# A change to a kernel

A Trainium2 kernel in Tile for eight cores. Each change is traced through the code before it is run; then its result is given, and at the end why.

## The inputs

From the reference program:

~~~python
kernel_name = 'mk_prb_d2_jaxref_r8_5742ad'
~~~

The reference program's inputs, by name, type and shape, before any split over the cores:

~~~text
L0_attn_X: bfloat16 [2, 1024, 512]
L0_attn_Wq: bfloat16 [512, 512]
L0_attn_Wk: bfloat16 [512, 128]
L0_attn_Wv: bfloat16 [512, 128]
L0_attn_Wo: bfloat16 [512, 512]
L0_ffn_W: bfloat16 [512, 512]
L0_ffn_bias: bfloat16 [512]
L0_ffn_A: bfloat16 [16, 16, 512]
L0_ffn_Bf: bfloat16 [16, 512, 16]
L0_ffn_coeffs: bfloat16 [16]
L0_ffn_scales: bfloat16 [16]
L1_attn_bv_q: bfloat16 [4, 128]
L1_attn_bv_k: bfloat16 [4, 128]
L1_attn_bv_v: bfloat16 [4, 128]
L1_ffn_router_w: bfloat16 [512, 16]
L1_ffn_router_b: bfloat16 [16]
L1_ffn_router_bias: bfloat16 [16]
L1_ffn_ew1: bfloat16 [16, 512, 128]
L1_ffn_eb1: bfloat16 [16, 128]
L1_ffn_ew2: bfloat16 [16, 512, 128]
L1_ffn_eb2: bfloat16 [16, 128]
L1_ffn_ew3: bfloat16 [16, 128, 512]
L1_ffn_eb3: bfloat16 [16, 512]
L1_ffn_sw1: bfloat16 [512, 256]
L1_ffn_sb1: bfloat16 [256]
L1_ffn_sw2: bfloat16 [512, 256]
L1_ffn_sb2: bfloat16 [256]
L1_ffn_sw3: bfloat16 [256, 512]
L1_ffn_sb3: bfloat16 [512]
~~~

## The kernel

This version passes the check below. Parts that the changes do not touch are left out, as marked.

~~~python
from contextlib import ExitStack
import ml_dtypes
import numpy as np
import concourse.bass as bass
from concourse import mybir
F32 = mybir.dt.float32
BF16 = mybir.dt.bfloat16
I32 = mybir.dt.int32
ALU = mybir.AluOpType
ACTF = mybir.ActivationFunctionType
AX = mybir.AxisListType
GROUPS = [list(range(8))]
NEG = -1.0e30
SHIFT = 300.0
def input_shard_spec():
    eight = ("core_a", "core_b", "hbm")
    return {"L0_ffn_W": (eight, None), "L0_ffn_Bf": (None, eight, None)}
def _tables():
    j = np.arange(64)
    inv = 1.0 / 10000.0 ** (np.arange(8, dtype=np.float32) / 8)
    rope = np.zeros((8, 2, 128, 32), np.float32)
    small = np.zeros((8, 2, 128, 16), np.float32)
    diag = np.zeros((8, 128, 32), np.float32)
    p = np.arange(128)
    for r in range(8):
        for g in range(2):
            t = np.concatenate([8 * (j + 64 * g) + r] * 2)
            bt = p // 64
            ang = t[:, None].astype(np.float32) * inv[None, :]
            rope[r, g, :, 0:8] = np.cos(ang)
            rope[r, g, :, 8:16] = np.cos(ang)
            rope[r, g, :, 16:24] = -np.sin(ang)
            rope[r, g, :, 24:32] = np.sin(ang)
            key = np.tile(np.arange(8), 2)
            bk = np.repeat(np.arange(2), 8)
            ok = (key[None, :] <= t[:, None]) & (bk[None, :] == bt[:, None])
            small[r, g] = np.where(ok, 0.0, NEG)
        kk = 8 * (p % 16) + p // 16
        qq = 8 * np.arange(16) + r
        ok = kk[:, None] <= qq[None, :]
        diag[r, :, 0:16] = np.where(ok, 3.0e38, 0.0)
        diag[r, :, 16:32] = np.where(ok, 1.0, 0.0)
    ident = np.eye(128, dtype=np.float32)
    er = np.zeros((16, 256), np.float32)
    for e in range(16):
        er[e, e * 16 : e * 16 + 16] = 1.0
    bones = np.zeros((128, 2, 128), np.float32)
    for r in range(2):
        bones[r, r, :] = 1.0
    iota = (16.0 - np.arange(16, dtype=np.float32))[None, :]
    bf = ml_dtypes.bfloat16
    masks = np.concatenate([small[:, 0], small[:, 1], diag], axis=2)
    return (
        np.ascontiguousarray(rope.transpose(0, 2, 1, 3)).reshape(8, 128, 64),
        masks.astype(bf),
        ident.astype(bf),
        er,
        bones.reshape(128, 256).astype(bf),
        iota,
    )
def kernel(tc, ins, outs):
    nc = tc.nc
    out = outs[0]
    pe, dve, act, pool, sp = nc.tensor, nc.vector, nc.scalar, nc.gpsimd, nc.sync
    tabs = [nc.inline_tensor(a, name=f"tab{i}") for i, a in enumerate(_tables())]
    rope_t, mask_t, ident_t, er_t, bones_t, iota_t = tabs
    ET = mybir.EngineType
    with ExitStack() as ctx:
        cst = ctx.enter_context(tc.tile_pool(name="cst", bufs=1))
        wk = ctx.enter_context(tc.tile_pool(name="wk", bufs=2))
        pp = ctx.enter_context(tc.tile_pool(name="pp", bufs=5))
        psS = ctx.enter_context(tc.tile_pool(name="psS", bufs=2, space=bass.MemoryType.PSUM))
        psM = ctx.enter_context(tc.tile_pool(name="psM", bufs=2, space=bass.MemoryType.PSUM))
        psO = ctx.enter_context(tc.tile_pool(name="psO", bufs=1, space=bass.MemoryType.PSUM))
        psY = ctx.enter_context(tc.tile_pool(name="psY", bufs=1, space=bass.MemoryType.PSUM))
        ctx.enter_context(tc.manual_schedule(engines={ET.PE, ET.DVE, ET.Activation, ET.SP, ET.Pool}))
        pid = nc.sync.partition_id()
        def sb(shape, dt, name, tag=None, bufs=1):
            return cst.tile(shape, dt, name=name, tag=tag or name, bufs=bufs)
        early = tc.tile_pool(name="early", bufs=1)
        ea = early.__enter__()
        late = []
        def eb(shape, dt, name, tag=None, bufs=1):
            return ea.tile(shape, dt, name=name, tag=tag or name, bufs=bufs)
        def lb(shape, dt, name, tag=None, bufs=1):
            if not late:
                early.__exit__(None, None, None)
                late.append(ctx.enter_context(tc.tile_pool(name="late", bufs=1, reuse_waits="tile")))
            return late[0].tile(shape, dt, name=name, tag=tag or name, bufs=bufs)
        def mtile(shape, dt):
            return psM.tile(shape, dt, name="m", tag="m")
        heavy = []
        def load(out_ap, in_ap, depth=None):
            ins_ = sp.dma_start(out=out_ap, in_=in_ap)
            if depth:
                if len(heavy) >= depth:
                    tc.add_manual_dep(
                        ins_.ins, heavy[-depth].ins.name,
                        mybir.DependencyInfo(mybir.DependencyClass.Sync, mybir.DependencyReason.DATA), reason="queue depth")
                heavy.append(ins_)
            return ins_
        xq = [eb([128, 512], BF16, f"xq{g}") for g in range(2)]
        xr = ins["L0_attn_X"][:, :, :].rearrange("b (i r) d -> r b i d", r=8)
        ident = sb([128, 128], BF16, "ident")
# ... lines 105 to 109 left out
        def load_x(g):
            for b in range(2):
                sp.dma_start(
                    out=xq[g][64 * b : 64 * b + 64, :], in_=xr[bass.ds(pid, 1), b, 64 * g : 64 * g + 64, :].rearrange("o i d -> (o i) d"))
# ... lines 114 to 118 left out
        sp.dma_start(out=wq[:], in_=ins["L0_attn_Wq"][:, :].rearrange("(p k) n -> p k n", k=4))
        sp.dma_start(out=rope[:], in_=rope_t[bass.ds(pid, 1), :, :].rearrange("o p f -> (o p) f"))
        sp.dma_start(out=maskb[:], in_=mask_t[bass.ds(pid, 1), :, :].rearrange("o p f -> (o p) f"))
        qs = [eb([128, 2, 4, 4, 32], BF16, f"qs{g}") for g in range(2)]
        ks = [eb([128, 8, 32], BF16, f"ks{g}") for g in range(2)]
        vp = [sb([128, 2, 4, 8, 32], BF16, f"vp{g}") for g in range(2)]
# ... lines 125 to 127 left out
        b3 = sb([32, 512], BF16, "b3")
        ones = sb([128, 1], BF16, "ones")
        gm = [sb([128, 8], F32, f"gm{g}") for g in range(2)]
        gt = [sb([128, 32], BF16, f"gt{g}") for g in range(2)]
        pool.memset(nhalf[:], -0.5)
        half = sb([128, 1], BF16, "half")
        pool.memset(half[:], 0.5)
        def clear_kq(g):
            dve.memset(ks[g][:], 0.0)
            dve.memset(ks[g][:, :, 16:17], 1.0)
            dve.memset(qs[g][:], 0.0)
        def clear_v(g, eng):
            eng.memset(vp[g][:], 0.0)
            eng.memset(vp[g][:, :, :, :, 16:17], 1.0)
        clear_kq(0)
        kz = eb([128, 2, 4, 16], BF16, "kz")
        wz = sb([128, 512], BF16, "wz")
        dve.memset(wz[:], 0.0)
        def warm(n):
            wp = psS.tile([128, 2, 512], F32, name="S", tag="S")
            for i in range(n):
                pe.matmul(wp[:, i % 2, :], wz[:, 0:128], wz[:], start=True, stop=True, skip_group_check=True)
        def dm(n, place="Y"):
            wp = (psY if place == "Y" else psO).tile([128, 512], F32, name="dm", tag=place)
            for i in range(n):
                pe.matmul(wp[:], wz[:, 0:128], wz[:], start=True, stop=True, skip_group_check=True)
        warm(14)
        dve.memset(kz[:], 0.0)
        clear_v(0, dve)
        clear_kq(1)
        pool.memset(ones[:], 1.0)
        for g in range(2):
            pool.memset(gm[g][:], -3.0e38)
            pool.memset(gt[g][:], 0.0)
            pool.memset(gt[g][:, 16:17], 1.0)
        pool.memset(ones1[:], 1.0)
        pool.memset(btile[:], 0.0)
        pool.memset(b3[:], 0.0)
        pool.tensor_tensor(out=idhalf[:], in0=ident[:], in1=half[:].to_broadcast([128, 128]), op=ALU.mult)
# ... lines 167 to 172 left out
        kr = [sb([128, 2, 2, 4, 8, 16], BF16, f"kr{g}") for g in range(2)]
        qT0 = [eb([128, 2, 4, 128], BF16, f"qT0{g}") for g in range(2)]
        qT = [sb([128, 2, 4, 128], BF16, f"qT{g}") for g in range(2)]
# ... lines 176 to 178 left out
        def ln_bn(x_ap, name):
            st = wk.tile([128, 6], F32, name=name + "_st")
            dve.bn_stats(out=st[:], in_=x_ap)
            return st
        def ln_rs(st, name):
            mv = wk.tile([128, 2], F32, name=name + "_mv")
            dve.bn_aggr(out=mv[:], in_=st[:])
            ve = wk.tile([128, 1], F32, name=name + "_ve")
            dve.tensor_scalar(out=ve[:], in0=mv[:, 1:2], scalar1=1e-5, scalar2=None, op0=ALU.add)
            rs = wk.tile([128, 1], F32, name=name + "_rs")
            pool.tensor_tensor(out=rs[:], in0=ve[:], in1=nhalf[:], op=ALU.pow)
            return mv, rs
        def ln_stats(x_ap, name):
            return ln_rs(ln_bn(x_ap, name), name)
        def ln_apply(x_ap, out_ap, mv, rs):
            dve.tensor_scalar(out=out_ap, in0=x_ap, scalar1=mv[:, 0:1], scalar2=rs[:], op0=ALU.subtract, op1=ALU.mult)
        def xn_transpose(g):
            tp = mtile([128, 4, 128], BF16)
            xv = xn[g][:].rearrange("p (c k) -> p k c", k=4)
            for c in range(4):
                pe.transpose(tp[:, c, :], xv[:, c, :], ident[:])
            act.copy(out=xnT[g][:], in_=tp[:])
        def do_rope(src, n, g, outs4, name, hold=None):
            cosA = rope[:, 32 * g : 32 * g + 16]
            sinA = rope[:, 32 * g + 16 : 32 * g + 32]
            t1 = ea.tile([128, n, 16], F32, name=name + "_t1", tag="rt1", bufs=2)
            t2 = ea.tile([128, n, 16], F32, name=name + "_t2", tag="rt2", bufs=2)
# ... lines 206 to 213 left out
        def kv_proj(g):
            kv = mtile([128, 2, 128], F32)
            for n in range(2):
                for c in range(4):
                    pe.matmul(kv[:, n, :], xnT[g][:, c, :], wkv[:, n, c, :], start=(c == 0), stop=(c == 3))
            return kv
        def k_rope(g, kv):
            def fin(t1, t2):
                dve.tensor_tensor(out=ks[g][:, :, 0:16], in0=t1[:], in1=t2[:], op=ALU.add)
            do_rope(kv[:, 0, :], 8, g, fin, "rk")
            act.copy(out=vown[g][:], in_=kv[:, 1, :])
        def k_transpose(g):
            tp = mtile([128, 2, 128], BF16)
            for h in range(2):
                pe.transpose(tp[:, h, :], ks[g][:, 4 * h : 4 * h + 4, :].rearrange("p k d -> p (k d)"), ident[:])
            act.copy(out=kown[g][:], in_=tp[:])
        def kv_gather(g):
            with tc.collective(replica_groups=GROUPS, shared_outs=[kg[g][:], vg[g][:]], sems=2) as cc:
                i1 = cc.remote_dma_broadcast_einops(
                    kg[g][:].rearrange("p r h i -> p r (h i)"), kown[g][:].rearrange("p h i -> p (h i)"),
                    remote_sem=cc.sems[0], repeat="R p f -> S p R f")
                i2 = cc.remote_dma_broadcast_einops(
                    vg[g][:], vown[g][:], remote_sem=cc.sems[1], repeat="R (k r) f -> S (R r) k f", sizes={"r": 16})
                cc.wait_inc(cc.sems[0], i1, acquire=[kg[g][:]])
                cc.wait_inc(cc.sems[1], i2, acquire=[vg[g][:]])
        def k_unpack(g, b, hs=(0, 1)):
            for h in hs:
                dve.tensor_copy(
                    out=kr[g][:, b, h].rearrange("p k r i -> p r k i"),
                    in_=kg[g][:, :, h, 64 * b : 64 * b + 64].rearrange("p r (k i) -> p r k i", k=4))
        def v_unpack(g):
            dve.tensor_copy(
                out=vp[g][:, :, :, :, 0:16].rearrange("p b k h d -> p (b k) h d"),
                in_=vg[g][:].rearrange("p k (h d) -> p k h d", d=16))
        def q_transpose(g, dst, h, eng):
            tp = mtile([128, 4, 128], BF16)
            for gg in range(4):
                pe.transpose(tp[:, gg, :], qs[g][:, h, gg, :, :].rearrange("p s d -> p (s d)"), ident[:])
            if eng is act:
                act.copy(out=dst[:, h], in_=tp[:])
            else:
                dve.tensor_copy(out=dst[:, h], in_=tp[:])
        def q_proj(g):
            qp = (psO, psY)[g].tile([128, 512], F32, name="qp", tag="OY"[g])
            for c in range(4):
                pe.matmul(qp[:], xnT[g][:, c, :], wq[:, c, :], start=(c == 0), stop=(c == 3))
            return qp
        def q_rope(g, qp, hold=None):
            def fin(t1, t2):
                for h in range(2):
                    o4 = qs[g][:, h, :, :, 0:16].rearrange("p g s d -> p s g d")
                    a4 = t1[:, 16 * h : 16 * h + 16, :].rearrange("p (s g) d -> p s g d", s=4)
                    b4 = t2[:, 16 * h : 16 * h + 16, :].rearrange("p (s g) d -> p s g d", s=4)
                    dve.tensor_tensor(out=o4, in0=a4, in1=b4, op=ALU.add)
            do_rope(qp[:], 32, g, fin, "rq", hold)
        def first_keys():
            for s in range(4):
                rows = slice(32 * s, 32 * s + 32)
                dve.tensor_copy(
                    out=kz[rows, :, s, :].rearrange("p h (b r) -> p h b r", b=2),
                    in_=kg[0][rows, :, :, :].rearrange("p r h (b i) -> p h b r i", b=2)[:, :, :, :, 0])
        def shift_scores(g):
            S = mtile([128, 8, 64], F32)
            pe.matmul(
                S[:].rearrange("p a (s k) -> p (a s) k", s=4), ident[:],
                maskb[:, 16 * g : 16 * g + 16].unsqueeze(1).to_broadcast([128, 32, 16]),
                start=True, stop=False, skip_group_check=True)
            for hg in range(8):
                pe.matmul(
                    S[:, hg, :], qT0[g][:, hg // 4, hg % 4, :], kz[:, hg // 4].rearrange("p s k -> p (s k)"),
                    start=False, stop=True, skip_group_check=True)
            return S
        def shift_write(g, h, S):
            hs = slice(4 * h, 4 * h + 4)
            dve.tensor_reduce(
                out=cmax[g][:, hs], in_=S[:, hs].rearrange("p a (s k) -> p a s k", s=4), axis=AX.X, op=ALU.max)
            dve.tensor_scalar(
                out=qs[g][:, h, :, :, 16], in0=cmax[g][:, hs], scalar1=SHIFT, scalar2=-1.0, op0=ALU.add, op1=ALU.mult)
# ... lines 292 to 308 left out
        def ffn_a():
            wps = mtile([128, 2], F32)
            for c in range(2):
                pe.matmul(wps[:, c : c + 1], er[:, c * 128 : (c + 1) * 128], cwf[:], start=True, stop=True)
            dve.tensor_copy(out=wer[:], in_=wps[:])
        def ffn_b():
            tpb = mtile([128, 2, 64], BF16)
            for c in range(2):
                pe.transpose(tpb[:, c, :], bfs[:, 8 * c : 8 * c + 8, :].rearrange("o e r -> o (e r)"), ident[0:64, 0:64])
            for c in range(2):
                dve.tensor_scalar(out=bft[:, c, :], in0=tpb[:, c, :], scalar1=wer[:, c : c + 1], scalar2=None, op0=ALU.mult)
        wfh = []
        def ffn_c(half):
# ... lines 322 to 333 left out
            with tc.collective(replica_groups=GROUPS, shared_outs=[wfg[:]], sems=1) as cc:
                i1 = cc.remote_dma_broadcast_einops(
                    wfg[:].rearrange("p r d o -> p r (d o)"), wfo[:].rearrange("p d o -> p (d o)"),
                    remote_sem=cc.sems[0], repeat="R p f -> S p R f")
                cc.wait_inc(cc.sems[0], i1, acquire=[wfg[:]])
        def ffn_x(g, half):
            fp = mtile([128, 256], F32)
            cs = slice(256 * half, 256 * half + 256)
            for c in range(4):
                pe.matmul(fp[:].rearrange("p (r o) -> p r o", r=4), xnT[g][:, c, :], wfg[:, 4 * half : 4 * half + 4, c, :], start=(c == 0), stop=(c == 3))
            dve.tensor_tensor(out=xF[g][:, cs], in0=fp[:], in1=xF[g][:, cs], op=ALU.add)
# ... lines 345 to 387 left out
        sp.dma_start(out=gate_u[:], in_=kg[1][0:1, 7, 0, 0:16])
        D = 4
        wo = sb([128, 4, 512], BF16, "wo")
# ... lines 391 to 394 left out
        for n, nm in enumerate(("q", "k", "v")):
# ... lines 396 to 409 left out
        for n, nm in enumerate(("sw1", "sw2")):
# ... lines 411 to 415 left out
        for ep in range(8):
# ... lines 417 to 426 left out
        def bind_0():
            dve.scalar_tensor_tensor(
                out=ab[:], in0=bvT[:].rearrange("p n h -> p (n h)"), scalar=-1.0, in1=bvT[:].rearrange("p n h -> p (n h)"), op0=ALU.mult, op1=ALU.max)
        def bind_a():
            ap_ = mtile([128, 12], F32)
            pe.matmul(ap_[:], onesq[:], ab[:], start=True, stop=True)
            dve.tensor_copy(out=al[:].rearrange("p n h -> p (n h)"), in_=ap_[:])
            sg = eb([128, 2, 4], F32, "sg")
            dve.tensor_scalar(out=sg[:], in0=bvT[:, 0:2, :], scalar1=0.0, scalar2=2.0, op0=ALU.is_ge, op1=ALU.mult)
            dve.tensor_scalar(out=sg[:], in0=sg[:], scalar1=-1.0, scalar2=None, op0=ALU.add)
            qk2 = eb([128, 4], F32, "qk2")
            cst_scale = float(128.0**-0.5 * 4.0 * 0.5 / (128.0 * 128.0))
            dve.tensor_tensor(out=qk[:], in0=sg[:, 0, :], in1=sg[:, 1, :], op=ALU.mult)
            dve.tensor_tensor(out=qk2[:], in0=al[:, 0, :], in1=al[:, 1, :], op=ALU.mult)
            dve.scalar_tensor_tensor(out=qk[:], in0=qk[:], scalar=cst_scale, in1=qk2[:], op0=ALU.mult, op1=ALU.mult)
        def bind_b():
            sgv = eb([128, 512], F32, "sgv")
            dve.tensor_scalar(out=sgv[:], in0=bvB[:], scalar1=0.0, scalar2=2.0, op0=ALU.is_ge, op1=ALU.mult)
            alv = eb([128, 4], F32, "alv")
            dve.tensor_scalar(out=alv[:], in0=al[:, 2, :], scalar1=0.5 / 128.0, scalar2=None, op0=ALU.mult)
            dve.scalar_tensor_tensor(
                out=vbB[:], in0=sgv[:].rearrange("p (h d) -> p h d", h=4), scalar=-1.0,
                in1=alv[:].unsqueeze(2).to_broadcast([128, 4, 128]), op0=ALU.add, op1=ALU.mult)
        mD = maskb[:, 32:48]
# ... lines 451 to 454 left out
        oT = {}
        def q0w(G, k):
            q0 = 16 * (k - 4 * G) if k >= 4 * G else 0
            return q0, 64 - q0
        def offsets(u):
            offs = [0]
            for b, h, k in u["items"]:
                offs.append(offs[-1] + 4 * q0w(u["G"], k)[1])
            return offs
        def unit_s(u):
            G, sp2 = u["G"], u["sp2"]
            offs = offsets(u)
            S = psS.tile([128, 2, 512], F32, name="S", tag="S")
# ... lines 468 to 477 left out
            P = pp.tile([128, 2, 512], BF16, name=tag, tag=tag, bufs=2 if u["shared"] else 5)
# ... lines 479 to 491 left out
        def pair_pv(pair, bsel, last=False):
            G = pair[0]["G"]
            offs = offsets(pair[0])
            O = Ot[(G, bsel)]
            first = True
            for n, (b, h, k) in enumerate(pair[0]["items"]):
# ... lines 498 to 500 left out
                for u in pair:
                    P = Pt[id(u)]
                    for s2 in range(2):
# ... lines 504 to 508 left out
                        if first:
                            tc.add_manual_dep(
# ... lines 511 to 513 left out
        def o_copy(G, b):
            if G not in oT:
                oT[G] = sb([128, 2, 4, 2, 64], BF16, f"oT{G}")
            dve.tensor_copy(out=oT[G][:, :, :, b, :], in_=Ot[(G, b)][:])
        def norm_steps(G):
            hold = {}
            def ntile(shape, dt):
                if G == 0:
                    return mtile(shape, dt)
                return psS.tile(shape, dt, name="Sn", tag="S")
            def a():
                tp = ntile([128, 2, 4, 128], BF16)
                for h in range(2):
                    for g in range(4):
                        pe.transpose(tp[:, h, g, :], oT[G][:, h, g].rearrange("p b i -> p (b i)"), ident[:])
                t5 = tp[:].rearrange("p h g (s d) -> p (h g) s d", s=4)
                rd = wk.tile([128, 8, 4], F32, name="rd")
                dve.reciprocal(out=rd[:], in_=t5[:, :, :, 16])
                On = wk.tile([128, 512], BF16, name="On", bufs=1)
                for h in range(2):
                    dve.tensor_tensor(
                        out=On[:, 256 * h : 256 * h + 256].rearrange("p (s g d) -> p g s d", s=4, g=4), in0=t5[:, 4 * h : 4 * h + 4, :, 0:16],
                        in1=rd[:, 4 * h : 4 * h + 4].unsqueeze(3).to_broadcast([128, 4, 4, 16]), op=ALU.mult)
                hold["On"] = On
            def t():
                onT = wk.tile([128, 4, 128], BF16, name="onT", bufs=1)
                tq = ntile([128, 4, 128], BF16)
                for c in range(4):
                    pe.transpose(tq[:, c, :], hold["On"][:, c * 128 : (c + 1) * 128], ident[:])
                dve.tensor_copy(out=onT[:], in_=tq[:])
                hold["t"] = onT
            def p(half):
                cs = slice(256 * half, 256 * half + 256)
                if G == 0:
                    px = mtile([128, 256], F32)
                else:
                    if half == 0:
                        hold["px"] = ntile([128, 2, 512], F32)
                    px = hold["px"][:, half, 0:256]
                for c in range(4):
                    pe.matmul(px if G else px[:], hold["t"][:, c, :], wo[:, c, cs], start=(c == 0), stop=(c == 3))
                if half == 0:
                    hold["st"] = wk.tile([128, 2, 6], F32, name="ln1_st")
                dve.tensor_tensor(out=x1[G][:, cs], in0=px if G else px[:], in1=xF[G][:, cs], op=ALU.add)
                dve.bn_stats(out=hold["st"][:, half, :], in_=x1[G][:, cs])
            return dict(a=a, t=t, p0=lambda: p(0), p1=lambda: p(1), hold=hold)
        k1r, v1g, p1h = {}, {}, []
        def layer1_steps(G):
            hd = {}
            if G == 0:
                p1h.append(lb([128, 8, 2, 4, 64], BF16, "p1"))
            p1 = p1h[0]
            def ln():
                hd["st"] = ln_rs(L[G]["hold"]["st"], "ln1")
            def ap():
                xn1 = wk.tile([128, 512], BF16, name="xn1")
                ln_apply(x1[G][:], xn1[:], *hd["st"])
                hd["xn1"] = xn1
            def trp():
                x1P = lb([128, 4, 128], BF16, f"x1P_{G}")
                tp = mtile([128, 4, 128], BF16)
                xv = hd["xn1"][:].rearrange("p (c k) -> p k c", k=4)
                for c in range(4):
                    pe.transpose(tp[:, c, :], xv[:, c, :], ident[:])
                dve.tensor_copy(out=x1P[:], in_=tp[:])
                hd["x1P"] = x1P
            def tr():
                xn1 = hd["xn1"]
                x1T = lb([128, 4, 128], BF16, f"x1T_{G}")
                tp = mtile([128, 4, 128], BF16)
                for c in range(4):
                    pe.transpose(tp[:, c, :], xn1[:, c * 128 : (c + 1) * 128], ident[:])
                act.copy(out=x1T[:], in_=tp[:])
                v1 = lb([128, 512], BF16, f"v1_{G}")
                dve.tensor_tensor(out=v1[:], in0=xn1[:], in1=vbB[:].rearrange("p h d -> p (h d)"), op=ALU.mult)
                hd["v1"] = v1
                hd["x1T"] = x1T
                k1g = lb([128, 8, 4, 128], BF16, f"k1g_{G}", "kA", 1)
                v1g[G] = lb([128, 8, 512], BF16, f"v1g_{G}")
                hd["k1g"] = k1g
                v1 = hd["v1"]
                with tc.collective(replica_groups=GROUPS, shared_outs=[k1g[:], v1g[G][:]], sems=2) as cc:
                    i1 = cc.remote_dma_broadcast_einops(
                        k1g[:].rearrange("p r h i -> p r (h i)"), x1T[:].rearrange("p h i -> p (h i)"),
                        remote_sem=cc.sems[0], repeat="R p f -> S p R f")
                    i2 = cc.remote_dma_broadcast_einops(
                        v1g[G][:], v1[:], remote_sem=cc.sems[1], repeat="R (k r) f -> S (R r) k f", sizes={"r": 16})
                    cc.wait_inc(cc.sems[0], i1, acquire=[k1g[:]])
                    cc.wait_inc(cc.sems[1], i2, acquire=[v1g[G][:]])
            def q1_scale():
                q1T = lb([128, 4, 128], BF16, f"q1T_{G}")
                hd["q1T"] = q1T
                for h in range(4):
                    dve.tensor_scalar(out=q1T[:, h, :], in0=hd["x1T"][:, h, :], scalar1=qk[:, h : h + 1], scalar2=None, op0=ALU.mult)
            def unpack(h, eng):
                if h == 0:
                    k1r[G] = lb([128, 4, 2, 4, 8, 16], BF16, f"k1r_{G}")
                k1g = hd["k1g"]
                for b in range(2):
                    o = k1r[G][:, h, b].rearrange("p k r i -> p r k i")
                    i = k1g[:, :, h, 64 * b : 64 * b + 64].rearrange("p r (k i) -> p r k i", k=4)
                    if eng is act:
                        act.copy(out=o, in_=i)
                    else:
                        eng.tensor_copy(out=o, in_=i)
            def router_a():
                lg = mtile([128, 16], F32)
                for c in range(4):
                    pe.matmul(lg[:], hd["x1P"][:, c, :], rw[:, c, :], start=(c == 0), stop=False)
                pe.matmul(lg[:], ident[:], rbB[:, 0, :], start=False, stop=True)
                mx = wk.tile([128, 1], F32, name="mx")
                dve.tensor_reduce(out=mx[:], in_=lg[:], axis=AX.X, op=ALU.max, negate=True)
                ex = wk.tile([128, 16], F32, name="ex")
                sm = wk.tile([128, 1], F32, name="sm")
                act.activation(out=ex[:], in_=lg[:], func=ACTF.Exp, bias=mx[:], accum_out=sm[:])
                hd["ex"], hd["sm"] = ex, sm
            def router_b():
                rs = wk.tile([128, 1], F32, name="rsm")
                dve.reciprocal(out=rs[:], in_=hd["sm"][:])
                sc = wk.tile([128, 16], F32, name="sc")
                dve.scalar_tensor_tensor(out=sc[:], in0=hd["ex"][:], scalar=rs[:], in1=rbB[:, 1, :], op0=ALU.mult, op1=ALU.add)
                dve.tensor_reduce(out=gm[G][:, 0:4], in_=sc[:].rearrange("p (g e) -> p g e", g=4), axis=AX.X, op=ALU.max)
                g8 = wk.tile([128, 8], F32, name="g8")
                dve.max(out=g8[:], in_=gm[G][:])
                pen = wk.tile([128, 4], F32, name="pen")
                dve.tensor_scalar(out=pen[:], in0=gm[G][:, 0:4], scalar1=g8[:, 1:2], scalar2=NEG, op0=ALU.is_lt, op1=ALU.mult)
                mk = wk.tile([128, 16], F32, name="mk")
# ... lines 641 to 643 left out
                e8 = wk.tile([128, 8], F32, name="e8")
                dve.max(out=e8[:], in_=mk[:])
                sel = wk.tile([128, 16], BF16, name="sel")
# ... lines 647 to 649 left out
            def slots_a():
                cp = mtile([1, 16], F32)
                pe.matmul(cp[:], ones[:], hd["sel"][:], start=True, stop=True)
                key = sb([1, 16], F32, f"key{G}")
                dve.scalar_tensor_tensor(out=key[:], in0=cp[:], scalar=0.5, in1=iota[:], op0=ALU.is_gt, op1=ALU.mult)
                v8 = wk.tile([1, 8], F32, name="v8")
                dve.max(out=v8[:], in_=key[:])
                ix = sb([1, 8], mybir.dt.uint32, f"ix{G}")
                dve.max_index(out=ix[:], in_max=v8[:], in_values=key[:])
                hd["ix"], hd["key"], hd["v8"] = ix, key, v8
                hd["e"] = {}
            def slots_b():
                more = sb([1, 1], I32, f"more{G}")
                dve.tensor_scalar(out=more[:], in0=hd["v8"][0:1, 7:8], scalar1=0.5, scalar2=None, op0=ALU.is_gt)
                hd["more"] = more
            def load_slots(base):
                ix = hd["ix"] if base == 0 else hd["ix2"]
                _, vals = nc.values_load_multi_w_load_instructions(
                    ix[0:1, :], engines=[ET.PE], min_val=0, max_val=15,
                    skip_runtime_bounds_check_because="position found by max_index in a row of 16")
                hd["e"][base] = list(vals)
            def gates(base):
                es = hd["e"][base]
                gp = mtile([128, 8], F32)
                for j in range(8):
                    pe.matmul(gp[:, j : j + 1], idhalf[:], gt[G][:, bass.ds(es[j], 1)], start=(j == 0), stop=True, skip_group_check=True)
                gs = wk.tile([128, 8], F32, name="gs", tag=f"gs{base}", bufs=1)
                dve.tensor_copy(out=gs[:], in_=gp[:])
                hd[("gs", base)] = gs
            def yinit():
                tg = mtile([32, 128], BF16)
                pe.transpose(tg[:], gt[G][:], ident[:])
                gT = wk.tile([32, 128], BF16, name="gT")
                dve.tensor_copy(out=gT[:], in_=tg[:])
                hd["gT"] = gT
            def yinit2():
                yw = 512 // len(hd["Y"])
                for j, Y in enumerate(hd["Y"]):
                    pe.matmul(Y[:], hd["gT"][:], b3[:, j * yw : j * yw + yw], start=False, stop=False, skip_group_check=True)
            def moe_p(base, ep, e):
                if e == 0:
                    if G == 1 and (base is None or (base == 0 and ep % 2)):
                        p = psS.tile([128, 2, 512], F32, name="S", tag="S")[:, 0, :].rearrange("p (n e i) -> p n e i", e=2, n=2)
# ... lines 693 to 710 left out
            def moe_t(base, ep):
                th = wk.tile([128, 2, 128], BF16, name="th", tag=f"moth{base or 0}", bufs=1 if base == 8 else 2)
                act.activation(out=th[:], in_=hd[("p", base, ep)][:, 0], func=ACTF.Tanh, scale=0.5)
                hd[("th", base, ep)] = th
            def moe_v(base, ep):
                p, th = hd[("p", base, ep)], hd[("th", base, ep)]
                u = wk.tile([128, 2, 128], BF16, name="u", tag=f"mou{base or 0}", bufs=1 if base == 8 else 2)
                dve.scalar_tensor_tensor(out=u[:], in0=th[:], scalar=1.0, in1=p[:, 0], op0=ALU.add, op1=ALU.mult)
                v = wk.tile([128, 2, 128], BF16, name="v", tag=f"mov{base or 0}", bufs=1 if base == 8 else 3)
# ... lines 720 to 727 left out
            def moe_h(base, ep, eng):
                tp = mtile([128, 2, 128], BF16)
                for e in range(2):
                    pe.transpose(tp[:, e, :], hd[("v", base, ep)][:, e, :], ident[:])
                hT = wk.tile([128, 2, 128], BF16, name="hT", tag=f"mohT{base or 0}", bufs=1 if base == 8 else 3)
                if eng is act:
                    act.copy(out=hT[:], in_=tp[:])
                else:
                    dve.tensor_copy(out=hT[:], in_=tp[:])
                hd[("h", base, ep)] = hT
            def moe_a(base, ep):
                moe_p(base, ep, 0)
                moe_p(base, ep, 1)
                moe_t(base, ep)
                moe_v(base, ep)
                moe_h(base, ep, dve)
            def moe_b(base, ep):
                hT = hd[("h", base, ep)]
                if base is None:
                    if G == 0:
                        hd["Y"] = [psY.tile([128, 512], F32, name="Y", tag="Y")]
                    else:
                        hd["Y"] = [psO.tile([128, 256], F32, name="Y", tag="O"), psY.tile([128, 256], F32, name="Y", tag="Y")]
                for e in range(2):
                    rt = sw3[:, e, :] if base is None else w3[:, bass.ds(hd["e"][base][2 * ep + e], 1), :].rearrange("p o i -> p (o i)")
                    yw = 512 // len(hd["Y"])
                    for j, Y in enumerate(hd["Y"]):
                        pe.matmul(Y[:], hT[:, e, :], rt[:, j * yw : j * yw + yw], start=(base is None and e == 0), stop=False, skip_group_check=True)
# ... lines 756 to 785 left out
            def at_s(u):
                S = psS.tile([128, 2, 512], F32, name="S", tag="S")
# ... lines 788 to 793 left out
                T = pp.tile([128, 2, 512], BF16, name="P", tag="P")
# ... lines 795 to 802 left out
            def at_d(u):
                T = hd[("T", id(u))]
# ... lines 805 to 833 left out
            def fin_h(half):
                cs = slice(256 * half, 256 * half + 256)
                yo = lb([128, 256], BF16, f"yoh_{half}")
                dve.tensor_tensor(out=yo[:], in0=hd["Y"][half][:], in1=x1[G][:, cs], op=ALU.add)
                hd[("yo", half)] = yo
            def fin_all():
                fgs = [lb([128, 8, 256], BF16, f"fgh_{half}") for half in range(2)]
                with tc.collective(replica_groups=GROUPS, shared_outs=[fgs[0][:], fgs[1][:]], sems=2) as cc:
# ... lines 842 to 844 left out
                    for half in range(2):
                        cc.wait_inc(cc.sems[half], incs[half], acquire=[fgs[half][:]])
                for half in range(2):
                    for b, eng in enumerate((sp, act)):
# ... lines 849 to 851 left out
            def at_pv(u, heads=range(4)):
                for h in heads:
                    for b, k, bank, off in u:
                        pe.matmul(
                            hd["Y"][h * 128 // (512 // len(hd["Y"]))][64 * b : 64 * b + 64, h * 128 % (512 // len(hd["Y"])) : h * 128 % (512 // len(hd["Y"])) + 128], p1[:, k, b, h, :],
                            v1g[k // 4][:, 4 * b + k % 4, h * 128 : (h + 1) * 128], start=False, stop=False, skip_group_check=True)
            def zero_p1():
                for kk in range(1, 4):
                    pool.memset(p1[:, kk + 4 * G, :, :, 0 : 16 * kk], 0.0)
            def fin_y():
                yo = lb([128, 512], BF16, f"yo_{G}")
                hd["yo"] = yo
                dve.tensor_tensor(out=yo[:], in0=hd["Y"][0][:], in1=x1[G][:], op=ALU.add)
            def fin_g():
                yo = hd["yo"]
                fg = lb([128, 8, 512], BF16, f"fg_{G}", "fg", 1)
                with tc.collective(replica_groups=GROUPS, shared_outs=[fg[:]], sems=1) as cc:
                    i1 = cc.remote_dma_broadcast_einops(fg[:], yo[:], remote_sem=cc.sems[0], repeat="R p f -> S p R f")
                    cc.wait_inc(cc.sems[0], i1, acquire=[fg[:]])
                for b in range(2):
                    sp.dma_start(
                        out=out[b, 512 * G : 512 * G + 512, :].rearrange("(i r) d -> i r d", r=8),
                        in_=fg[64 * b : 64 * b + 64, :, :])
# ... lines 875 to 899 left out
            return d
        def unit(G, sp2, items, shared=False):
            return dict(G=G, sp2=sp2, items=items, shared=shared)
        plan = []
        for G in range(2):
            packs = [(0, 1, 3)] if G == 0 else [(0, 1), (2, 3), (4, 5, 7)]
            us = {b: [[unit(G, sp2, [(b, h, k) for k in pk]) for sp2 in range(2)] for h in range(2) for pk in packs] for b in range(2)}
            sh = [unit(G, sp2, [(b, h, 2 if G == 0 else 6) for b in range(2) for h in range(2)], True) for sp2 in range(2)]
            seq = [(pr, 0, None) for pr in us[0]] + [(sh, 0, "o0")] + [(pr, 1, None) for pr in us[1]]
            seq[-1] = (seq[-1][0], 1, sh)
            plan += seq
        L = {}
        def steps(G, names):
            for nm in names.split():
                if nm == "p0" and G == 0:
                    L[0].update(layer1_steps(0))
                    dve.tensor_scalar(out=sw3[:], in0=sw3[:], scalar1=0.5, scalar2=None, op0=ALU.mult)
                L[G][nm]()
        def open_layer(G):
            L[G] = dict(norm_steps(G), **layer1_steps(G))
        sh1 = []
        sh1 = []
        sh1 = []
        lo = [
            lambda: (dm(1, "O"), q_transpose(1, qT0[1], 0, dve), ffn_a()),
            lambda: (q_transpose(1, qT0[1], 1, dve), dm(1)),
            lambda: sh1.append(shift_scores(1)),
            lambda: (shift_write(1, 0, sh1[0]), shift_write(1, 1, sh1[0]), dm(2)),
            lambda: (ffn_b(), dm(2)),
            lambda: (q_transpose(1, qT[1], 0, act), dm(1)),
            lambda: (q_transpose(1, qT[1], 1, dve), ffn_c(0)),
            lambda: (ffn_c(1), k_unpack(1, 0), dm(1)),
            lambda: (dm(2), k_unpack(1, 1)),
            lambda: (dm(1), v_unpack(1), bind_0()),
        ]
        hi = ["bind dm1", "a", "X00", "t dm1", "X01", "p0", "p1 ln", "X10", "X11 ap dm1", "dm2", "tp dm1", "tr dm1", "rt zp dm1", "Sx", "Sy", "rb dm2", "Sv dm2", "sl Sh k0P k1P k2P k3P dm2", "sn yi ld dm2", "g sb m0x",
              "m0y y2", "m0v m1x", "m1y m0h q1", "m1v m0b m2x", "m2y m1h s0 s1", "m1b"]
        def slot(n):
            if n < len(lo):
                if lo[n]:
                    lo[n]()
                return
            n -= len(lo)
            if n == 0:
                ab_now()
            if n < len(hi):
                steps(0, hi[n])
        def ab_now():
            L[0] = dict(norm_steps(0))
            for g in range(2):
                for half in range(2):
                    L[0][f"X{g}{half}"] = lambda g=g, half=half: ffn_x(g, half)
            L[0]["bind0"] = bind_0
            L[0]["bind"] = lambda: (bind_a(), bind_b())
            L[0]["dm1"] = lambda: dm(1)
            L[0]["dm2"] = lambda: dm(2)
        def pv_of(entry):
            pair, b, extra = entry
            G = pair[0]["G"]
            if (G, b) not in Ot:
                Ot[(G, b)] = psO.tile([128, 2, 4, 64], F32, name="O", tag="O")
            pair_pv(pair, b, last=extra is not None)
            if extra == "o0":
                o_copy(G, 0)
            elif extra is not None:
                pair_pv(extra, 1, last=True)
                o_copy(G, 1)
        k = 0
        for n in range(len(plan) + 1):
# ... lines 969 to 977 left out
            if n:
                pv_of(plan[n - 1])
                slot(k)
                k += 1
        open_layer(1)
        while k < len(lo) + len(hi):
            slot(k)
            k += 1
        dm(1, "O")
        steps(0, "m2v")
        steps(1, "a")
        steps(0, "m3x")
        steps(1, "t")
        steps(0, "m3y d0")
        steps(1, "p0 p1 ln")
        steps(0, "m2h m2b v0 m3v")
        dm(2, "O")
        steps(1, "ap")
        steps(0, "d1")
        steps(1, "tp tr rt zp rb Sx Sy")
        steps(0, "m3h v1 m3b more")
        dm(3, "O")
        steps(1, "sl sn")
        dm(3, "O")
        steps(1, "ld g Sv")
        steps(0, "fy")
        steps(1, "k0P k1P k2P k3P")
        steps(0, "fg")
        steps(1, "m0x m0y Sh yi sb m0v q1 m1x m1y m0h more s0 m1v d0 m2x m2y m0b m1h s1 y2 m2v d1 m1b m3x m3y m2h s2 m3v d2 m2b s3 v0 m3h d3 v1 m3b v2l v3l f0 v2r v3r f1 fa")
~~~

## The check

Each version is built for the chip and then run in the instruction-level simulator with its race detector on. The run must end, and the outputs must be finite and agree with the reference within bounds. A version can fail by a data race, a semaphore race, a deadlock, NaN or inf, wrong values, a read of memory that it has not written, or a refusal by the build. The simulator fills memory that was never written with NaN and refuses most reads of bytes that still belong to an earlier tile. Tile gives a tile its slot at its first write; tiles of one tag take their slots in the order in which the code first writes them, while other ready work may be reordered; a deadlock over slots is found when the kernel is built. The race detector takes semaphore waits and drains, with what follows from them, as order. Queue order serves between TensorE's matmuls and transposes, except in the row-tile case below; on another engine it does not order a compute instruction's write after an earlier compute instruction's read, whatever the distance. It also counts as data races, when nothing orders them, two engines on one PSUM bank and 32-partition quadrant, reads included; two matmuls from different row tiles of one tiling mode into one bank and quadrant; and two Pool instructions in which different Q7 cores both read or both write the same 16 partitions, the cores being counted from each operand's start partition. A wait on an engine's compute instruction covers its earlier compute instructions. Most reads of SBUF or PSUM bytes last written under another tensor's name are refused, padding included.

## Change 1, to the kernel above

~~~diff
--- before.py
+++ after.py
@@ -21,6 +21,7 @@
     rope = np.zeros((8, 2, 128, 32), np.float32)
     small = np.zeros((8, 2, 128, 16), np.float32)
     diag = np.zeros((8, 128, 32), np.float32)
+    causal = np.zeros((8, 128, 512), np.float32)
     p = np.arange(128)
     for r in range(8):
         for g in range(2):
@@ -40,6 +41,8 @@
         ok = kk[:, None] <= qq[None, :]
         diag[r, :, 0:16] = np.where(ok, 3.0e38, 0.0)
         diag[r, :, 16:32] = np.where(ok, 1.0, 0.0)
+        tk = (8 * (16 * np.arange(4)[:, None, None] + np.arange(16)[None, None, :]) + np.arange(8)[None, :, None]).reshape(-1)
+        causal[r] = np.where(tk[None, :] <= (8 * (p % 64) + r)[:, None], 0.0, NEG)
     ident = np.eye(128, dtype=np.float32)
     er = np.zeros((16, 256), np.float32)
     for e in range(16):
@@ -57,13 +60,14 @@
         er,
         bones.reshape(128, 256).astype(bf),
         iota,
+        causal.astype(bf),
     )
 def kernel(tc, ins, outs):
     nc = tc.nc
     out = outs[0]
     pe, dve, act, pool, sp = nc.tensor, nc.vector, nc.scalar, nc.gpsimd, nc.sync
     tabs = [nc.inline_tensor(a, name=f"tab{i}") for i, a in enumerate(_tables())]
-    rope_t, mask_t, ident_t, er_t, bones_t, iota_t = tabs
+    rope_t, mask_t, ident_t, er_t, bones_t, iota_t, causal_t = tabs
     ET = mybir.EngineType
     with ExitStack() as ctx:
         cst = ctx.enter_context(tc.tile_pool(name="cst", bufs=1))
@@ -134,7 +138,7 @@
         pool.memset(half[:], 0.5)
         def clear_kq(g):
             dve.memset(ks[g][:], 0.0)
-            dve.memset(ks[g][:, :, 16:17], 1.0)
+            dve.memset(ks[g][:, :, 16:18], 1.0)
             dve.memset(qs[g][:], 0.0)
         def clear_v(g, eng):
             eng.memset(vp[g][:], 0.0)
@@ -150,7 +154,8 @@
         def dm(n, place="Y"):
             wp = (psY if place == "Y" else psO).tile([128, 512], F32, name="dm", tag=place)
             for i in range(n):
-                pe.matmul(wp[:], wz[:, 0:128], wz[:], start=True, stop=True, skip_group_check=True)
+                pe.matmul(wp[:], *((wo[:, 1, 0:128], wo[:, 0, :]) if L else (wz[:, 0:128], wz[:])), start=True, stop=True, skip_group_check=True)
+        L = {}
         warm(14)
         dve.memset(kz[:], 0.0)
         clear_v(0, dve)
@@ -527,7 +532,7 @@
                     for g in range(4):
                         pe.transpose(tp[:, h, g, :], oT[G][:, h, g].rearrange("p b i -> p (b i)"), ident[:])
                 t5 = tp[:].rearrange("p h g (s d) -> p (h g) s d", s=4)
-                rd = wk.tile([128, 8, 4], F32, name="rd")
+                rd = wk.tile([128, 8, 4], F32, name="rd", bufs=1)
                 dve.reciprocal(out=rd[:], in_=t5[:, :, :, 16])
                 On = wk.tile([128, 512], BF16, name="On", bufs=1)
                 for h in range(2):
@@ -535,6 +540,9 @@
                         out=On[:, 256 * h : 256 * h + 256].rearrange("p (s g d) -> p g s d", s=4, g=4), in0=t5[:, 4 * h : 4 * h + 4, :, 0:16],
                         in1=rd[:, 4 * h : 4 * h + 4].unsqueeze(3).to_broadcast([128, 4, 4, 16]), op=ALU.mult)
                 hold["On"] = On
+                cl = wk.tile([128, 8, 4], F32, name="cl", bufs=1)
+                dve.tensor_scalar(out=cl[:], in0=rd[:], scalar1=1e-30, scalar2=1e34, op0=ALU.max, op1=ALU.min)
+                hold["rd"], hold["cl"] = rd, cl
             def t():
                 onT = wk.tile([128, 4, 128], BF16, name="onT", bufs=1)
                 tq = ntile([128, 4, 128], BF16)
@@ -542,6 +550,60 @@
                     pe.transpose(tq[:, c, :], hold["On"][:, c * 128 : (c + 1) * 128], ident[:])
                 dve.tensor_copy(out=onT[:], in_=tq[:])
                 hold["t"] = onT
+            def okay():
+                rd, cl = hold["rd"], hold["cl"]
+                dve.tensor_tensor(out=cl[:], in0=cl[:], in1=rd[:], op=ALU.is_equal)
+                okp = wk.tile([128, 1], F32, name="okp", bufs=1)
+                dve.tensor_reduce(out=okp[:], in_=cl[:].rearrange("p a b -> p (a b)"), axis=AX.X, op=ALU.min)
+                hold["okp"] = okp
+            def true_max():
+                mx = [wk.tile([128, 8, 4], F32, name=nm, bufs=1) for nm in ("rd", "cl")]
+                zp = sb([128, 2, 4, 4, 32], BF16, "tmz")
+                for hg in range(8):
+                    h, gg = hg // 4, hg % 4
+                    for s in range(4):
+                        rows = slice(32 * s, 32 * s + 32)
+                        for kgp in range(G + 1):
+                            M = mtile([128, 512], F32)
+                            if kgp == G:
+                                pe.matmul(M[:], ident[:], wz[:], start=True, stop=False, skip_group_check=True)
+                            for b in range(2):
+                                pe.matmul(
+                                    M[64 * b : 64 * b + 64, :], qT[G][rows, h, gg, 64 * b : 64 * b + 64],
+                                    kr[kgp][rows, b, h].rearrange("p k r i -> p (k r i)"), start=(kgp != G), stop=True, skip_group_check=True)
+                            dve.tensor_reduce(out=mx[kgp][:, hg, s : s + 1], in_=M[:], axis=AX.X, op=ALU.max)
+                if G:
+                    dve.tensor_tensor(out=mx[0][:], in0=mx[0][:], in1=mx[1][:], op=ALU.max)
+                dve.memset(zp[:], 0.0)
+                dve.tensor_scalar(
+                    out=zp[:].rearrange("p h g s d -> p (h g) s d")[:, :, :, 17], in0=mx[0][:], scalar1=-1.0, scalar2=None, op0=ALU.mult)
+                for h in range(2):
+                    tp = mtile([128, 4, 128], BF16)
+                    for gg in range(4):
+                        pe.transpose(tp[:, gg, :], zp[:, h, gg].rearrange("p s d -> p (s d)"), ident[:])
+                    dve.tensor_tensor(out=qT[G][:, h], in0=qT[G][:, h], in1=tp[:], op=ALU.add)
+                flip = 0
+                for b in range(2):
+                    O = psO.tile([128, 2, 4, 64], F32, name="tmO", tag="O")
+                    for h in range(2):
+                        for k in range(4 * G + 4):
+                            q0, w = q0w(G, k)
+                            for s in range(4):
+                                rows = slice(32 * s, 32 * s + 32)
+                                S = mtile([128, 512], F32)
+                                pe.matmul(
+                                    S[:, 0 : 4 * w].rearrange("p (g w) -> p g w", g=4), kr[k // 4][rows, b, h, k % 4].rearrange("p r i -> p (r i)"),
+                                    qT[G][rows, h, :, 64 * b + q0 : 64 * b + 64], start=True, stop=True, skip_group_check=True)
+                                P = zp[:, flip % 2].rearrange("p g s d -> p (g s d)")
+                                flip += 1
+                                act.activation(out=P[:, 0 : 4 * w], in_=S[:, 0 : 4 * w], func=ACTF.Exp, scale=0.25)
+                                if k >= 4 * G:
+                                    v = P[:, 0 : 4 * w].rearrange("p (g w) -> p g w", w=w)[:, :, 0:16]
+                                    dve.tensor_tensor(out=v, in0=v, in1=mD.unsqueeze(1).to_broadcast([128, 4, 16]), op=ALU.min)
+                                pe.matmul(
+                                    O[rows, h, :, q0:64], vp[k // 4][:, b, k % 4, 4 * h + s, :], P[:, 0 : 4 * w].rearrange("p (g w) -> p g w", g=4),
+                                    start=(h == 0 and k == 0), stop=(h == 1 and k == 4 * G + 3), skip_group_check=True)
+                    dve.tensor_copy(out=oT[G][:, :, :, b, :], in_=O[:])
             def p(half):
                 cs = slice(256 * half, 256 * half + 256)
                 if G == 0:
@@ -556,8 +618,9 @@
                     hold["st"] = wk.tile([128, 2, 6], F32, name="ln1_st")
                 dve.tensor_tensor(out=x1[G][:, cs], in0=px if G else px[:], in1=xF[G][:, cs], op=ALU.add)
                 dve.bn_stats(out=hold["st"][:, half, :], in_=x1[G][:, cs])
-            return dict(a=a, t=t, p0=lambda: p(0), p1=lambda: p(1), hold=hold)
+            return dict(a=a, t=t, ok=okay, tm=true_max, p0=lambda: p(0), p1=lambda: p(1), hold=hold)
         k1r, v1g, p1h = {}, {}, []
+        okall = sb([128, 2, 8], BF16, "okall")
         def layer1_steps(G):
             hd = {}
             if G == 0:
@@ -579,26 +642,30 @@
                 hd["x1P"] = x1P
             def tr():
                 xn1 = hd["xn1"]
-                x1T = lb([128, 4, 128], BF16, f"x1T_{G}")
+                x1F = lb([128, 514], BF16, f"x1T_{G}")
+                pool.tensor_copy(out=x1F[:, 512:514], in_=L[G]["hold"]["okp"][:].to_broadcast([128, 2]))
+                x1T = x1F[:, 0:512].rearrange("p (h i) -> p h i", h=4)
                 tp = mtile([128, 4, 128], BF16)
                 for c in range(4):
                     pe.transpose(tp[:, c, :], xn1[:, c * 128 : (c + 1) * 128], ident[:])
-                act.copy(out=x1T[:], in_=tp[:])
+                act.copy(out=x1T, in_=tp[:])
                 v1 = lb([128, 512], BF16, f"v1_{G}")
                 dve.tensor_tensor(out=v1[:], in0=xn1[:], in1=vbB[:].rearrange("p h d -> p (h d)"), op=ALU.mult)
                 hd["v1"] = v1
                 hd["x1T"] = x1T
-                k1g = lb([128, 8, 4, 128], BF16, f"k1g_{G}", "kA", 1)
+                k1F = lb([128, 8, 514], BF16, f"k1g_{G}", "kA", 1)
+                k1g = k1F[:, :, 0:512].rearrange("p r (h i) -> p r h i", h=4)
+                hd["k1F"] = k1F
                 v1g[G] = lb([128, 8, 512], BF16, f"v1g_{G}")
                 hd["k1g"] = k1g
                 v1 = hd["v1"]
-                with tc.collective(replica_groups=GROUPS, shared_outs=[k1g[:], v1g[G][:]], sems=2) as cc:
+                with tc.collective(replica_groups=GROUPS, shared_outs=[k1F[:], v1g[G][:]], sems=2) as cc:
                     i1 = cc.remote_dma_broadcast_einops(
-                        k1g[:].rearrange("p r h i -> p r (h i)"), x1T[:].rearrange("p h i -> p (h i)"),
+                        k1F[:], x1F[:],
                         remote_sem=cc.sems[0], repeat="R p f -> S p R f")
                     i2 = cc.remote_dma_broadcast_einops(
                         v1g[G][:], v1[:], remote_sem=cc.sems[1], repeat="R (k r) f -> S (R r) k f", sizes={"r": 16})
-                    cc.wait_inc(cc.sems[0], i1, acquire=[k1g[:]])
+                    cc.wait_inc(cc.sems[0], i1, acquire=[k1F[:]])
                     cc.wait_inc(cc.sems[1], i2, acquire=[v1g[G][:]])
             def q1_scale():
                 q1T = lb([128, 4, 128], BF16, f"q1T_{G}")
@@ -609,6 +676,8 @@
                 if h == 0:
                     k1r[G] = lb([128, 4, 2, 4, 8, 16], BF16, f"k1r_{G}")
                 k1g = hd["k1g"]
+                if h == 0:
+                    pool.tensor_copy(out=okall[:, G, :], in_=hd["k1F"][:, :, 512])
                 for b in range(2):
                     o = k1r[G][:, h, b].rearrange("p k r i -> p r k i")
                     i = k1g[:, :, h, 64 * b : 64 * b + 64].rearrange("p r (k i) -> p r k i", k=4)
@@ -908,10 +977,9 @@
             seq = [(pr, 0, None) for pr in us[0]] + [(sh, 0, "o0")] + [(pr, 1, None) for pr in us[1]]
             seq[-1] = (seq[-1][0], 1, sh)
             plan += seq
-        L = {}
         def steps(G, names):
             for nm in names.split():
-                if nm == "p0" and G == 0:
+                if nm == "p0" and G == 0 and "ln" not in L[0]:
                     L[0].update(layer1_steps(0))
                     dve.tensor_scalar(out=sw3[:], in0=sw3[:], scalar1=0.5, scalar2=None, op0=ALU.mult)
                 L[G][nm]()
@@ -932,7 +1000,7 @@
             lambda: (dm(2), k_unpack(1, 1)),
             lambda: (dm(1), v_unpack(1), bind_0()),
         ]
-        hi = ["bind dm1", "a", "X00", "t dm1", "X01", "p0", "p1 ln", "X10", "X11 ap dm1", "dm2", "tp dm1", "tr dm1", "rt zp dm1", "Sx", "Sy", "rb dm2", "Sv dm2", "sl Sh k0P k1P k2P k3P dm2", "sn yi ld dm2", "g sb m0x",
+        hi = ["bind dm1", "a", "X00", "t dm1", "X01 ok", "p0", "p1 ln", "X10", "X11 ap dm1", "dm2", "tp dm1", "tr dm1", "rt zp dm1", "Sx", "Sy", "rb dm2", "Sv dm2", "sl Sh k0P k1P k2P k3P dm2", "sn yi ld dm2", "g sb m0x",
               "m0y y2", "m0v m1x", "m1y m0h q1", "m1v m0b m2x", "m2y m1h s0 s1", "m1b"]
         def slot(n):
             if n < len(lo):
@@ -946,6 +1014,7 @@
                 steps(0, hi[n])
         def ab_now():
             L[0] = dict(norm_steps(0))
+            sp.dma_start(out=wz[:], in_=causal_t[bass.ds(pid, 1), :, :].rearrange("o p f -> (o p) f"))
             for g in range(2):
                 for half in range(2):
                     L[0][f"X{g}{half}"] = lambda g=g, half=half: ffn_x(g, half)
@@ -983,13 +1052,21 @@
         while k < len(lo) + len(hi):
             slot(k)
             k += 1
+        def verdict():
+            fp = mtile([1, 16], F32)
+            pe.matmul(fp[:], ones[:], okall[:].rearrange("p a b -> p (a b)"), start=True, stop=True)
+            bs = sb([1, 1], F32, "bs")
+            dve.tensor_reduce(out=bs[:], in_=fp[:], axis=AX.X, op=ALU.min)
+            bad = sb([1, 1], I32, "bad")
+            dve.tensor_scalar(out=bad[:], in0=bs[:], scalar1=127.5, scalar2=None, op0=ALU.is_lt)
+            return bad
         dm(1, "O")
         steps(0, "m2v")
         steps(1, "a")
         steps(0, "m3x")
         steps(1, "t")
         steps(0, "m3y d0")
-        steps(1, "p0 p1 ln")
+        steps(1, "p0 p1 ok ln")
         steps(0, "m2h m2b v0 m3v")
         dm(2, "O")
         steps(1, "ap")
@@ -1003,4 +1080,19 @@
         steps(0, "fy")
         steps(1, "k0P k1P k2P k3P")
         steps(0, "fg")
-        steps(1, "m0x m0y Sh yi sb m0v q1 m1x m1y m0h more s0 m1v d0 m2x m2y m0b m1h s1 y2 m2v d1 m1b m3x m3y m2h s2 m3v d2 m2b s3 v0 m3h d3 v1 m3b v2l v3l f0 v2r v3r f1 fa")
+        steps(1, "m0x m0y Sh yi sb m0v q1 m1x m1y m0h more s0 m1v d0 m2x m2y m0b m1h s1 y2 m2v d1 m1b m3x m3y m2h s2 m3v d2 m2b s3 v0 m3h")
+        bad = verdict()
+        steps(1, "d3 v1 m3b v2l v3l f0 v2r v3r f1 fa")
+        def redo():
+            for G in range(2):
+                steps(G, "tm")
+            moes = " ".join(f"m{ep}{c}" for ep in range(4) for c in "xyvhb")
+            for G in range(2):
+                open_layer(G)
+                att = " ".join(f"{c}{i}" for i in range(L[G]["n"]) for c in "sdv")
+                steps(G, f"a ok t p0 p1 ln ap tp tr rt zp rb Sx Sy Sv Sh sl sn ld g sb yi y2 {moes} q1 k0P k1P k2P k3P {att} more")
+                steps(G, "fy fg" if G == 0 else "f0 f1 fa")
+        rv = nc.values_load(
+            bad[0:1, 0:1], min_val=0, max_val=1, skip_runtime_bounds_check_because="result of a comparison")
+        with tc.If(rv > 0):
+            redo()
~~~

### Trace

1. Hunks in order.
   - `_tables` gains `causal` [8,128,512], returned as bf16 and bound to `causal_t`.
   - `clear_kq` sets key columns 16 and 17 to 1.
   - `dm` multiplies `wo` slices once `L` is non-empty; `L = {}` moves up.
   - `rd` drops to one buffer. `cl` and `okp` join `wk`; `okay` and `true_max` are added, with `tmz` (2048 bytes per partition) in `cst`.
   - `okall` [128,2,8] is added.
   - `x1T` becomes a view of `x1F` [128,514], and `k1g` a view of `k1F` [128,8,514] under tag `kA`; the first collective sends 514 columns.
   - `unpack` copies column 512 into `okall`.
   - The `p0` guard tests for "ln", and `hi` gains `ok`.
   - `ab_now` loads `causal_t` into `wz`.
   - `verdict`, `redo` and a final `tc.If(rv > 0)` are added.

2. Causal table. `tk` has shape [4,8,16] in order k, r, i, with value 8*(16k+i)+r, flattened to 512. Row p has limit 8*(p%64)+r. First entry: k=r=i=0, token 0. Entry 128: k=1, token 128. Last: 8*63+7=511. This is the `p k r i` order of `kr`, and `causal_t[bass.ds(pid, 1), :, :]` is [128,512] after the rearrange, the shape and dtype of `wz`. It closes.

3. Does column 17 alter the ordinary scores? `dve.memset(qs[g][:], 0.0)` leaves q column 17 at 0, `q_rope` writes 0:16 and `shift_write` writes 16. The key's 1 therefore multiplies 0 in `shift_scores` and the units. The Pool and DVE neighbours of the memset are unchanged. The scores keep their values.

4. `dm` and `wz`. Before `ab_now`, `L` is empty and `wz` zeros are read. `ab_now` runs in slot 10, sets `L[0]`, then issues the DMA into `wz`. That is a write after PE reads of a tracked tile, so Tile makes SP wait on PE. Could PE wait on something behind this SP load? The PE `wz` reads that it waits for precede it in program order, so no cycle arises. Later `dm` calls read `wo[:, 1, 0:128]` and `wo[:, 0, :]`, [128,128] and [128,512] bf16. Step `p` reads all four `wo` chunks, so its load (lines left out) has to cover both slices. Output is one bank of 512 fp32. A dummy product is never read.

5. `a`, `okay` and the single buffers. For G=0, `a` writes `rd` and `cl`; `X01 ok` reads both and writes `okp`, which `tr` reads on Pool. For G=1, `a` comes after the whole `hi` list, so the previous tiles have had their last read in program order. `okp` of G=1 is first written after `tr` of G=0. No slot cycle. `max`, `min` and `is_equal` have fp32 SBUF operands, with no second PSUM input.

6. What value does `okp` take? Column 16 of `vp` is 1, so `t5[..., 16]` is the softmax sum. The shift is max over the first keys plus 300, scaled by 0.25: the first-key term is about e^-75, or 2.7e-33. bf16 near 300 has spacing 2, an error of up to 1, hence a factor e^0.25. The reciprocal is at most about 5e32, below 1e34. It falls under 1e-30 only if a score exceeds the first-key maximum by some 570 before scaling, which ordinary drawn data should not do. Clamping leaves `rd` unchanged, equality gives 1, and the minimum is 1.

7. Widened exchange. `x1F[:, 512:514]` is written by Pool from `okp` broadcast to [128,2]; `x1F[:, 0:512]` by the ACT copy. All 514 columns are written before the remote DMA reads `x1F[:]`. The destination is `k1F[:]` [128,8,514], row pitch 1028 bytes, so each row starts on a 4-byte boundary. `acquire` and `shared_outs` both name `k1F[:]`. `k1g` indexes 0:512 as h,i; for h=3, b=1 it ends at 512. Nothing reads 513. The extra bytes are 32 per partition in `kA` and 4 in each `x1F`.

8. `okall` and `verdict`. `unpack` with h=0 writes `okall[:, G, :]` from [128,8] with stride 514, on Pool, SBUF only, same partitions on both sides, so each Q7 core keeps its own 16. Both k0 steps precede `verdict`. The matmul of `ones` [128,1] with [128,16] puts 128 in each of 16 columns, each core summing the same gathered flags. Minimum 128; `is_lt` 127.5 gives 0. The `m` tile for `fp` is requested after `m3h`, whose transpose is evacuated by its copy. Then `bad` is int32 0 and `rv > 0` is false on all eight cores alike, so the collectives in `redo` are skipped by all.

9. The build still lays out `redo`. Names: "tm" is in `norm_steps`, and `open_layer` supplies fresh dictionaries; `"ln" not in L[0]` stops a second halving of `sw3`. `L[G]["n"]`, `v2` and `v3` rest on dictionary lines left out and are not guessed at. `p1h.append(lb(...))` makes a tile that is never written; since a slot comes at first write, and `p1 = p1h[0]` stays the old tile, it takes no slot. `cl` as `mx[1]` for G=0 is likewise unwritten.

10. Do the `true_max` row tiles conflict? Each s uses its own `M` or `S` from two `m` banks, and a bank comes back only after the reduce or the ACT read. Within one `M` both b matmuls share the row tile and write separate quadrants. `O` takes K=128 with M=32, in quadrant s. `start` at h=0,k=0 clears the bank's bits for that quadrant; h=1 then overwrites on clear bits, and later k add. Every operand is legal: at most 512 columns, one PSUM input for the `qT` add. `zp` serves first as transpose source, then as two P buffers; Tile orders the reuse. `qT`, `kr`, `vp` and `oT` are `cst` tiles, so the closed early pool is not read.

11. Slots in `redo`: the reused one-buffer tags `x1T_0`, `kA`, `v1g_0`, `k1r_0` and `fg` have their old readers earlier in program order, and redo G=1 reads the new `v1g[0]`. The psO tile of the first G=1 `Y` is read by f0 before `tmO`. No cycle found.

12. Space: about 2.3 KB more, chiefly `tmz`; the total cannot be formed from the printed lines. Reusing `wz`, `rd` and `cl` suggests a tight budget, a remaining risk.

13. Weighing. No certain fault appears on the executed path. The riskiest new access is the flag column in `k1F`, closed by the Pool write into `x1F[:, 512:514]` and `acquire=[k1F[:]]`. What remains is a build refusal, for space or for collectives under a condition. The forecast is a pass, with a build refusal as the main alternative.

Verdict before the run: it passes the check (chance of passing: 64 in 100).

### Result

The version passed the check.

## Why change 1 passed

A near version deadlocked:

~~~text
concourse.bass_interp.DeadlockException: Deadlock detected!
Tile rd_1490 (needed by I-1491, InstReciprocal from kernel.py::536) is waiting for a slot of tag 'rd' (without tag= or offset=, a tile's tag is its name) of pool 'wk' (bufs=1); all of that tag's slots are held by rd_816.
If the tiles on a line above must be live at the same time, raise bufs= for their tag or give some of them another tag.
Core 0, ins I-1493, InstTensorTensor from kernel.py::539 deadlocked waiting for instruction I-1491, InstReciprocal from kernel.py::536 to complete in instruction I-1493
[cut]
~~~

From that version to this one:

~~~diff
--- before.py
+++ after.py
@@ -558,5 +558,5 @@
                 hold["okp"] = okp
             def true_max():
-                mx = (hold["rd"], hold["cl"])
+                mx = [wk.tile([128, 8, 4], F32, name=nm, bufs=1) for nm in ("rd", "cl")]
                 zp = sb([128, 2, 4, 4, 32], BF16, "tmz")
                 for hg in range(8):
~~~

The easiest place to break is the single slot of tag `rd` in `wk`. `rd = wk.tile([128, 8, 4], F32, name="rd", bufs=1)` is made by step `a` once per layer on the main path, and again in `redo`. G=1's `a` is issued in the main path, well before `redo()`, where `steps(G, "tm")` runs `true_max` on the still-bound first `L[0]`.

In the near version `mx = (hold["rd"], hold["cl"])` made G=0's `true_max` write and read the `rd` of G=0's first `a`. That tile's last use then lay in `redo`, behind the G=1 reciprocal that needs its slot. The message shows it: `rd_1490`, needed by I-1491, an InstReciprocal, waits because the slot is "held by rd_816"; I-1493 waits for I-1491. The message does not name the late user of `rd_816`, but the one line that differs does: `mx` took `hold["rd"]` there, and with that line replaced the deadlock is gone.

The rule, from the message and Tile's slot handling, is that with `bufs=1` every use of the old tile must come before the next tile's first write. `mx = [wk.tile([128, 8, 4], F32, name=nm, bufs=1) for nm in ("rd", "cl")]` takes fresh tiles, so the old `rd` ends with `okay`, ahead of G=1's `a`. G=0's `cl` was no obstacle: with `range(G + 1)` only `mx[0]` is touched. The run does not show that the `If` arm computes correctly: with the flag at 0, as expected, the arm is skipped.

On a chip. No chip run of this version is shown, and a pass in the simulator leaves that open.

The trace in hindsight. The forecast was right. Step 5 decided it: G=1's `a` follows the whole `hi` list and the old tiles have had their last read. It did not test `true_max`, the one later user that could have held `rd`; step 9 noticed only that `mx[1]` is a fresh, unwritten tile for G=0. Recounted: 514 columns give a 1028-byte pitch, and `tmz` is 2048 bytes. The result settles the space doubt of step 12 and the build-refusal doubt of step 13. Steps 9 and 11 rested partly on left-out dictionary lines (`n`, `f0`), and step 4 on the left-out load of `wo`. The values produced inside `redo` remain unsettled.

To carry over. When a late fallback reuses a tile kept in a dictionary, check whether another tile of its `bufs=1` tag is first written in between; if so, the kept tile's late use blocks that tile's first write, and the fallback needs a fresh tile, or the tag a higher `bufs`, or one of the tiles another tag.
